# Reordered prologue with piecewise first tiles, relocated small loads, and a split fp32 tail for the last row group

A Trainium2 kernel in raw Bass, reviewed for correctness before it was run.

## The reference

~~~python
import numpy as np
import jax
import jax.numpy as jnp
def _softmax(x, axis=-1):
    return jax.nn.softmax(x, axis=axis)
def _gelu(x):
    return jax.nn.gelu(x, approximate=True)
def _silu(x):
    return jax.nn.silu(x)
def _sigmoid(x):
    return jax.nn.sigmoid(x)
def _layernorm(x, axis=-1, eps=1e-05):
    m = jnp.mean(x, axis=axis, keepdims=True)
    v = jnp.var(x, axis=axis, keepdims=True)
    return (x - m) / jnp.sqrt(v + eps)
def _scatter_add(tgt, idx, src, axis=0):
    return tgt.at[idx].add(src)
def _segment_sum(src, seg, n):
    return jax.ops.segment_sum(src, seg, n)
kernel_name = 'mk_adj_preln_d1_adj_r2_4c57ce'
def setup_inputs(seed: int=0):
    np.random.seed(seed)
    _w = jnp.asarray
    def _rec_inputs():
        import jax
        import jax.numpy as jnp
        _gk = jax.random.key(seed)
        x = -0.0005207 + 1.001 * jax.random.normal(jax.random.fold_in(_gk, 1), (4096, 128), jnp.float32)
        _a = jax.random.bernoulli(jax.random.fold_in(_gk, 2), 0.00390625, (4096, 4096))
        _a = jnp.logical_or(_a, jnp.eye(4096, dtype=bool))
        _af = _a.astype(jnp.float32)
        _af = _af * jax.random.uniform(jax.random.fold_in(_gk, 3), (4096, 4096), jnp.float32, 0.05, 1)
        adj = _af
        return (x, adj)
    x, adj = _rec_inputs()
    def _L0_gnn_setup():
        import jax, jax.numpy as jnp
        import numpy as np
        N = 4096
        D = 128
        L = 3
        def _cxin_conv(x, a, eps, W, b):
            ax = a @ x
            h = ax + (1.0 + eps[0]) * ax
            for i in range(L):
                h = jax.nn.relu(h @ W[i].T + b[i])
            return h
        key = jax.random.key(seed)
        ks = jax.random.split(key, 8)
        s = 1.0 / np.sqrt(D)
        return {'x1': jax.random.normal(ks[0], (N, D), jnp.float32), 'x2': jax.random.normal(ks[1], (N, D), jnp.float32), 'G1': jax.random.uniform(ks[2], (N, N), jnp.float32), 'G2': jax.random.uniform(ks[3], (N, N), jnp.float32), 'eps1': jnp.zeros((1,), jnp.float32), 'eps2': jnp.zeros((1,), jnp.float32), 'W1': jax.random.normal(ks[4], (L, D, D), jnp.float32) * s, 'b1': jnp.zeros((L, D), jnp.float32), 'W2': jax.random.normal(ks[5], (L, D, D), jnp.float32) * s, 'b2': jnp.zeros((L, D), jnp.float32), 'Wm': jax.random.normal(ks[6], (D, 2 * D), jnp.float32) * (1.0 / np.sqrt(2 * D)), 'bm': jnp.zeros((D,), jnp.float32)}
    _L0_gnn_all = _L0_gnn_setup()
    _L0_gnn_in = {k: v for k, v in _L0_gnn_all.items() if k in ('x2', 'eps1', 'eps2', 'W1', 'b1', 'W2', 'b2', 'Wm', 'bm')}
    del _L0_gnn_all
    return {'x': x, 'adj': adj, 'L0_gnn_x2': _L0_gnn_in['x2'], 'L0_gnn_eps1': _L0_gnn_in['eps1'], 'L0_gnn_eps2': _L0_gnn_in['eps2'], 'L0_gnn_W1': _L0_gnn_in['W1'], 'L0_gnn_b1': _L0_gnn_in['b1'], 'L0_gnn_W2': _L0_gnn_in['W2'], 'L0_gnn_b2': _L0_gnn_in['b2'], 'L0_gnn_Wm': _L0_gnn_in['Wm'], 'L0_gnn_bm': _L0_gnn_in['bm']}
def reference(x, adj, L0_gnn_x2, L0_gnn_eps1, L0_gnn_eps2, L0_gnn_W1, L0_gnn_b1, L0_gnn_W2, L0_gnn_b2, L0_gnn_Wm, L0_gnn_bm):
    import jax
    import jax.numpy as jnp
    def _L0_gnn_ref(x1, x2, G1, G2, eps1, eps2, W1, b1, W2, b2, Wm, bm):
        import jax, jax.numpy as jnp
        import numpy as np
        N = 4096
        D = 128
        L = 3
        def _cxin_conv(x, a, eps, W, b):
            ax = a @ x
            h = ax + (1.0 + eps[0]) * ax
            for i in range(L):
                h = jax.nn.relu(h @ W[i].T + b[i])
            return h
        out1 = _cxin_conv(x1, G1, eps1, W1, b1)
        out2 = _cxin_conv(x2, G2, eps2, W2, b2)
        merged = jnp.concatenate((out1, out2), axis=1)
        return merged @ Wm.T + bm
    h = jnp.maximum(_layernorm(x, axis=-1), 0.0)
    x = x + _L0_gnn_ref(h, L0_gnn_x2, adj, adj, L0_gnn_eps1, L0_gnn_eps2, L0_gnn_W1, L0_gnn_b1, L0_gnn_W2, L0_gnn_b2, L0_gnn_Wm, L0_gnn_bm)
    return x
_drawn_inputs = setup_inputs
def setup_inputs(seed=0):
    import zlib
    import numpy as np
    out = dict(_drawn_inputs(seed))
    spreads = {'L0_gnn_b1': (0.0, 0.301), 'L0_gnn_b2': (0.0, 0.302), 'L0_gnn_bm': (0.0, 0.1)}
    factors = {}
    for name, (base, spread) in spreads.items():
        noise = np.random.default_rng([zlib.crc32(name.encode()), seed]).standard_normal(out[name].shape)
        drawn = base * np.exp(spread * noise) if base else spread * noise
        out[name] = jnp.asarray(drawn.astype(out[name].dtype))
    for name, factor in factors.items():
        out[name] = (out[name] * factor).astype(out[name].dtype)
    return out
~~~

## The kernel before

This version passed the check below.

~~~python
from contextlib import ExitStack
import concourse.bass as bass
from concourse import mybir
F32 = mybir.dt.float32
F32R = mybir.dt.float32r
ALU = mybir.AluOpType
ACT = mybir.ActivationFunctionType
P = 128
ROWS = 512
KB_TILE = 4
RING = 4
STAGE = 2
LAYERS = 3
LN_EPS = 1e-5
X2, H = 0, 1
def gnn_kernel(nc, adj_tiles, x, x2, x_t, weights_t, biases, eps, out_t):
    GROUPS, TILES = adj_tiles.shape[0], adj_tiles.shape[1]
    KBS = TILES * KB_TILE
    TILE_COLS = KB_TILE * ROWS
    CHUNK = KB_TILE * P
    MATS = 2 * LAYERS + 2
    EVACS = 2 * (LAYERS + 1)
    assert x.shape == (P, KBS * P) and GROUPS * ROWS == x_t.shape[1] and TILES % RING == 0
    with ExitStack() as ctx:
        def sb(name, shape, dt=F32):
            return ctx.enter_context(nc.sbuf_tensor(name, shape, dt))
        def bank(name):
            return ctx.enter_context(nc.psum_tensor(name, [P, ROWS], F32))
        def sem(name):
            return ctx.enter_context(nc.semaphore(name))
        adj_raw = sb("adj_raw", [P, RING, TILE_COLS])
        adj_hi = sb("adj_hi", [P, RING, TILE_COLS], F32R)
        adj_lo = sb("adj_lo", [P, RING, TILE_COLS], F32R)
        feat_hi = sb("feat_hi", [P, 2, KBS * P], F32R)
        feat_lo = sb("feat_lo", [P, 2, KBS * P], F32R)
        x2_raw = sb("x2_raw", [P, STAGE, CHUNK])
        x_raw = sb("x_raw", [P, STAGE, CHUNK])
        x_norm = sb("x_norm", [P, CHUNK])
        stats = sb("stats", [P, KB_TILE, 6])
        mean_var = sb("mean_var", [P, KB_TILE, 2])
        variance = sb("variance", [P, KB_TILE])
        root = sb("root", [P, KB_TILE])
        root_inv = sb("root_inv", [P, KB_TILE])
        half_quot = sb("half_quot", [P, KB_TILE])
        std = sb("std", [P, KB_TILE])
        rstd = sb("rstd", [P, KB_TILE])
        w_raw = sb("w_raw", [P, MATS * P])
        w_hi = sb("w_hi", [P, MATS * P], F32R)
        w_lo = sb("w_lo", [P, MATS * P], F32R)
        bias = sb("bias", [P, 2 * LAYERS + 1])
        eps_sb = sb("eps_sb", [P, 2])
        agg_scale = sb("agg_scale", [P, 2])
        act_hi = sb("act_hi", [P, 2, ROWS], F32R)
        act_lo = sb("act_lo", [P, 2, ROWS], F32R)
        act_full = sb("act_full", [P, 2, ROWS])
        x_res = sb("x_res", [P, ROWS])
        y_sb = sb("y_sb", [P, ROWS])
        acc = [bank("acc_x2"), bank("acc_h")]
        layer_ps = [[bank(f"layer_ps{i}{b}") for b in (X2, H)] for i in range(2)]
        merge_ps = bank("merge_ps")
        adj_landed = [sem(f"adj_landed{s}") for s in range(RING)]
        x2_landed = [sem(f"x2_landed{s}") for s in range(STAGE)]
        x_landed = [sem(f"x_landed{s}") for s in range(STAGE)]
        w_landed = sem("w_landed")
        small_landed = sem("small_landed")
        adj_hi_done = sem("adj_hi_done")
        adj_lo_done = sem("adj_lo_done")
        tile_used = sem("tile_used")
        x2_hi_done = sem("x2_hi_done")
        x2_lo_done = sem("x2_lo_done")
        h_hi_done = sem("h_hi_done")
        h_lo_done = sem("h_lo_done")
        stats_done = sem("stats_done")
        moments_done = sem("moments_done")
        variance_done = sem("variance_done")
        root_done = sem("root_done")
        std_step = sem("std_step")
        norm_done = sem("norm_done")
        w_hi_done = sem("w_hi_done")
        w_lo_done = sem("w_lo_done")
        scale_part = sem("scale_part")
        scale_done = sem("scale_done")
        acc_done = [sem("acc_x2_done"), sem("acc_h_done")]
        layer_done = sem("layer_done")
        merge_done = sem("merge_done")
        act_hi_done = sem("act_hi_done")
        act_lo_done = sem("act_lo_done")
        act_full_done = sem("act_full_done")
        y_done = sem("y_done")
        res_in_y_out = sem("res_in_y_out")
        def mat(w, i):
            return w[:, i * P:(i + 1) * P]
        def layer_mat(i, b):
            return i if b == H else LAYERS + i
        def layer_bias(i, b):
            return bias[:, layer_mat(i, b):layer_mat(i, b) + 1]
        def chunk(feat, b, c):
            return feat[:, b, c * CHUNK:(c + 1) * CHUNK]
        def uses(g, t):
            return g * (TILES // RING) + t // RING + 1
        block = ctx.enter_context(nc.Block())
        @block.sync
        def _(sp):
            def load_tile(g, t, reused):
                if reused:
                    sp.wait_ge(adj_lo_done, g * TILES + (t - RING + 1))
                sp.dma_start(adj_raw[:, t % RING, :], adj_tiles[g, t]).then_inc(adj_landed[t % RING], 16)
            for c in range(TILES):
                if c >= STAGE:
                    sp.wait_ge(x2_hi_done, c - STAGE + 1)
                    sp.wait_ge(x2_lo_done, c - STAGE + 1)
                sp.dma_start(x2_raw[:, c % STAGE, :], x2[:, c * CHUNK:(c + 1) * CHUNK]).then_inc(x2_landed[c % STAGE], 16)
                load_tile(0, c, c >= RING)
                if c >= STAGE:
                    sp.wait_ge(norm_done, c - STAGE + 1)
                sp.dma_start(x_raw[:, c % STAGE, :], x[:, c * CHUNK:(c + 1) * CHUNK]).then_inc(x_landed[c % STAGE], 16)
            with sp.Fori(1, GROUPS) as g:
                for t in range(TILES):
                    load_tile(g, t, True)
        @block.gpsimd
        def _(pool):
            pool.dma_start(eps_sb[:, :], eps.to_broadcast([P, 2])).then_inc(small_landed, 16)
            pool.dma_start(bias[:, :], biases).then_inc(small_landed, 16)
            pool.dma_start(w_raw[:, :], weights_t).then_inc(w_landed, 16)
            for c in range(TILES):
                pool.wait_ge(x2_landed[c % STAGE], 16 * (c // STAGE + 1))
                pool.wait_ge(x2_hi_done, c + 1)
                pool.tensor_tensor(chunk(feat_lo, X2, c), x2_raw[:, c % STAGE, :], chunk(feat_hi, X2, c),
                                   ALU.subtract).then_inc(x2_lo_done, 1)
        @block.scalar
        def _(act):
            def split_tile(g, t, reused):
                act.wait_ge(adj_landed[t % RING], 16 * uses(g, t))
                if reused:
                    act.wait_ge(tile_used, g * TILES + (t - RING + 1))
                act.activation(adj_hi[:, t % RING, :], adj_raw[:, t % RING, :], ACT.Copy).then_inc(adj_hi_done, 1)
            def take_aggregate(g, b):
                act.wait_ge(acc_done[b], g + 1)
                act.activation(act_full[:, b, :], acc[b][:, :], ACT.Copy,
                               scale=agg_scale[:, b:b + 1]).then_inc(act_full_done, 1)
            def take_layer(g, i, b):
                act.wait_ge(layer_done, g * (2 * LAYERS) + (2 * i + b + 1))
                act.activation(act_full[:, b, :], layer_ps[i % 2][b][:, :], ACT.Relu,
                               bias=layer_bias(i, b)).then_inc(act_full_done, 1)
            def rows(g):
                return bass.ds(g * ROWS, ROWS)
            def load_residual(g):
                act.dma_start(x_res[:, :], x_t[:, rows(g)]).then_inc(res_in_y_out, 16)
            def store(g):
                act.wait_ge(y_done, g + 1)
                act.dma_start(out_t[:, rows(g)], y_sb[:, :]).then_inc(res_in_y_out, 16)
            load_residual(0)
            for c in range(TILES):
                act.wait_ge(x2_landed[c % STAGE], 16 * (c // STAGE + 1))
                act.activation(chunk(feat_hi, X2, c), x2_raw[:, c % STAGE, :], ACT.Copy).then_inc(x2_hi_done, 1)
                act.wait_ge(variance_done, c + 1)
                act.activation(root[:, :], variance[:, :], ACT.Sqrt).then_inc(root_done, 1)
                split_tile(0, c, c >= RING)
                act.wait_ge(norm_done, c + 1)
                act.activation(chunk(feat_hi, H, c), x_norm[:, :], ACT.Relu).then_inc(h_hi_done, 1)
                if c == 0:
                    act.wait_ge(small_landed, 32)
                    act.wait_ge(w_landed, 16)
                    act.activation(w_hi[:, :], w_raw[:, :], ACT.Copy).then_inc(w_hi_done, 1)
            act.wait_ge(scale_done, 2)
            with act.Fori(1, GROUPS) as g:
                for t in range(TILES):
                    split_tile(g, t, True)
                    if t == 1:
                        for b in (X2, H):
                            take_aggregate(g - 1, b)
                    if 3 <= t < 3 + LAYERS:
                        for b in (X2, H):
                            take_layer(g - 1, t - 3, b)
                store(g - 1)
                load_residual(g)
            for b in (X2, H):
                take_aggregate(GROUPS - 1, b)
            for i in range(LAYERS):
                for b in (X2, H):
                    take_layer(GROUPS - 1, i, b)
            store(GROUPS - 1)
            act.wait_ge(res_in_y_out, 16 * 2 * GROUPS)
        @block.vector
        def _(dve):
            def split_tile(g, t, reused):
                dve.wait_ge(adj_hi_done, g * TILES + (t + 1))
                if reused:
                    dve.wait_ge(tile_used, g * TILES + (t - RING + 1))
                dve.tensor_tensor(adj_lo[:, t % RING, :], adj_raw[:, t % RING, :], adj_hi[:, t % RING, :],
                                  ALU.subtract).then_inc(adj_lo_done, 1)
            def split_activations(g, i):
                for b in (X2, H):
                    dve.wait_ge(act_full_done, g * EVACS + (2 * i + b + 1))
                    dve.tensor_copy(act_hi[:, b, :], act_full[:, b, :]).then_inc(act_hi_done, 1)
                    dve.wait_ge(act_hi_done, g * EVACS + (2 * i + b + 1))
                    dve.tensor_tensor(act_lo[:, b, :], act_full[:, b, :], act_hi[:, b, :],
                                      ALU.subtract).then_inc(act_lo_done, 1)
            def residual(g):
                dve.wait_ge(merge_done, g + 1)
                dve.wait_ge(res_in_y_out, 16 * (2 * g + 1))
                dve.scalar_tensor_tensor(out=y_sb[:, :], in0=merge_ps[:, :], scalar=bias[:, 2 * LAYERS:2 * LAYERS + 1],
                                         in1=x_res[:, :], op0=ALU.add, op1=ALU.add).then_inc(y_done, 1)
            dve.wait_ge(small_landed, 32)
            for n, b in enumerate((H, X2)):
                dve.tensor_scalar(agg_scale[:, b:b + 1], eps_sb[:, n:n + 1], 1.0, 1.0, ALU.add,
                                  ALU.add).then_inc(scale_done, 1)
            for c in range(TILES):
                dve.wait_ge(x_landed[c % STAGE], 16 * (c // STAGE + 1))
                xc = x_raw[:, c % STAGE, :]
                for k in range(KB_TILE):
                    dve.bn_stats(stats[:, k, :], xc[:, k * P:(k + 1) * P]).then_inc(stats_done, 1)
                dve.wait_ge(stats_done, KB_TILE * (c + 1))
                for k in range(KB_TILE):
                    dve.bn_aggr(mean_var[:, k, :], stats[:, k, :]).then_inc(moments_done, 1)
                dve.wait_ge(moments_done, KB_TILE * (c + 1))
                dve.tensor_scalar(variance[:, :], mean_var[:, :, 1], LN_EPS, None, ALU.add).then_inc(variance_done, 1)
                split_tile(0, c, c >= RING)
                dve.wait_ge(root_done, c + 1)
                dve.reciprocal(root_inv[:, :], root[:, :]).then_inc(std_step, 1)
                dve.wait_ge(std_step, 4 * c + 1)
                dve.scalar_tensor_tensor(out=half_quot[:, :], in0=variance[:, :], scalar=0.5, in1=root_inv[:, :],
                                         op0=ALU.mult, op1=ALU.mult).then_inc(std_step, 1)
                dve.wait_ge(std_step, 4 * c + 2)
                dve.scalar_tensor_tensor(out=std[:, :], in0=root[:, :], scalar=0.5, in1=half_quot[:, :],
                                         op0=ALU.mult, op1=ALU.add).then_inc(std_step, 1)
                dve.wait_ge(std_step, 4 * c + 3)
                dve.reciprocal(rstd[:, :], std[:, :]).then_inc(std_step, 1)
                dve.wait_ge(std_step, 4 * c + 4)
                for k in range(KB_TILE):
                    last = dve.tensor_scalar(x_norm[:, k * P:(k + 1) * P], xc[:, k * P:(k + 1) * P], mean_var[:, k, 0:1],
                                             rstd[:, k:k + 1], ALU.subtract, ALU.mult)
                last.then_inc(norm_done, 1)
                dve.wait_ge(norm_done, c + 1)
                dve.wait_ge(h_hi_done, c + 1)
                dve.scalar_tensor_tensor(out=chunk(feat_lo, H, c), in0=x_norm[:, :], scalar=0.0, in1=chunk(feat_hi, H, c),
                                         op0=ALU.max, op1=ALU.subtract).then_inc(h_lo_done, 1)
                if c == 0:
                    dve.wait_ge(w_landed, 16)
                    dve.wait_ge(w_hi_done, 1)
                    dve.tensor_tensor(w_lo[:, :], w_raw[:, :], w_hi[:, :], ALU.subtract).then_inc(w_lo_done, 1)
            with dve.Fori(1, GROUPS) as g:
                for t in range(TILES):
                    split_tile(g, t, True)
                    if t == 1:
                        split_activations(g - 1, 0)
                    if 3 <= t < 3 + LAYERS:
                        split_activations(g - 1, t - 2)
                    if t == 3 + LAYERS:
                        residual(g - 1)
            for i in range(LAYERS + 1):
                split_activations(GROUPS - 1, i)
            residual(GROUPS - 1)
        @block.tensor
        def _(pe):
            def aggregate(g, t, prologue):
                pe.wait_ge(adj_hi_done, g * TILES + (t + 1))
                for b in (X2, H):
                    if prologue:
                        pe.wait_ge((x2_hi_done, h_hi_done)[b], t + 1)
                        pe.wait_ge((x2_lo_done, h_lo_done)[b], t + 1)
                    elif t == 0:
                        pe.wait_ge(act_full_done, (g - 1) * EVACS + (b + 1))
                    for lo_tile in (False, True):
                        if lo_tile and b == X2:
                            pe.wait_ge(adj_lo_done, g * TILES + (t + 1))
                        for k in range(KB_TILE):
                            rows = (adj_lo if lo_tile else adj_hi)[:, t % RING, k * ROWS:(k + 1) * ROWS]
                            kb = t * KB_TILE + k
                            for feat in (feat_hi,) if lo_tile else (feat_hi, feat_lo):
                                mm = pe.matmul(acc[b][:, :], feat[:, b, kb * P:(kb + 1) * P], rows,
                                               start=(kb == 0 and not lo_tile and feat is feat_hi),
                                               stop=(kb == KBS - 1 and lo_tile))
                    if t == TILES - 1:
                        mm.then_inc(acc_done[b], 1)
                    if b == H and t < TILES - 1:
                        mm.then_inc(tile_used, 1)
                if t == TILES - 1:
                    pe.wait_ge(acc_done[H], g + 1)
                    pe.nop().then_inc(tile_used, 1)
            def product(out, terms):
                parts = [(mat(w, i), a[:, b, :]) for w, a in ((w_hi, act_hi), (w_lo, act_hi), (w_hi, act_lo))
                         for i, b in terms]
                for n, (w, a) in enumerate(parts):
                    mm = pe.matmul(out[:, :], w, a, start=(n == 0), stop=(n == len(parts) - 1))
                return mm
            def layer(g, i):
                for b in (X2, H):
                    pe.wait_ge(act_lo_done, g * EVACS + (2 * i + b + 1))
                    product(layer_ps[i % 2][b], [(layer_mat(i, b), b)]).then_inc(layer_done, 1)
            def merge(g):
                pe.wait_ge(act_lo_done, g * EVACS + EVACS)
                product(merge_ps, [(2 * LAYERS + 1, X2), (2 * LAYERS, H)]).then_inc(merge_done, 1)
            for t in range(TILES):
                aggregate(0, t, True)
            pe.wait_ge(w_hi_done, 1)
            pe.wait_ge(w_lo_done, 1)
            with pe.Fori(1, GROUPS) as g:
                for t in range(TILES):
                    aggregate(g, t, False)
                    if 1 <= t < 1 + LAYERS:
                        layer(g - 1, t - 1)
                    if t == 1 + LAYERS:
                        merge(g - 1)
            for i in range(LAYERS):
                layer(GROUPS - 1, i)
            merge(GROUPS - 1)
def kernel(x, adj, L0_gnn_x2, L0_gnn_eps1, L0_gnn_eps2, L0_gnn_W1, L0_gnn_b1, L0_gnn_W2, L0_gnn_b2, L0_gnn_Wm,
           L0_gnn_bm):
    import numpy as np
    import concourse.bacc as bacc
    from concourse.bass_utils import run_bass_kernel_spmd
    x, adj, x2 = np.asarray(x), np.asarray(adj), np.asarray(L0_gnn_x2)
    n, d = x.shape
    groups, tiles = n // ROWS, n // (P * KB_TILE)
    adj_tiles = np.ascontiguousarray(
        adj.reshape(groups, ROWS, P, tiles, KB_TILE).transpose(0, 3, 2, 4, 1)).reshape(groups, tiles, P, KB_TILE * ROWS)
    w1, w2, wm = np.asarray(L0_gnn_W1), np.asarray(L0_gnn_W2), np.asarray(L0_gnn_Wm)
    weights_t = np.concatenate([w.T for w in w1] + [w.T for w in w2] + [wm[:, :d].T, wm[:, d:].T], axis=1)
    biases = np.concatenate([np.asarray(L0_gnn_b1).T, np.asarray(L0_gnn_b2).T, np.asarray(L0_gnn_bm)[:, None]], axis=1)
    eps = np.concatenate([np.asarray(L0_gnn_eps1), np.asarray(L0_gnn_eps2)])[None, :]
    arrays = {
        "adj_tiles": adj_tiles,
        "x": np.ascontiguousarray(x).reshape(P, -1),
        "x2": np.ascontiguousarray(x2).reshape(P, -1),
        "x_t": np.ascontiguousarray(x.T),
        "weights_t": np.ascontiguousarray(weights_t),
        "biases": np.ascontiguousarray(biases),
        "eps": np.ascontiguousarray(eps),
    }
    nc = bacc.Bacc("TRN2", target_bir_lowering=False, num_devices=1)
    args = [nc.dram_tensor(name, a.shape, mybir.dt.from_np(a.dtype), kind="ExternalInput").ap()
            for name, a in arrays.items()]
    args.append(nc.dram_tensor("y_t", (d, n), F32, kind="ExternalOutput").ap())
    gnn_kernel(nc, *args)
    r = run_bass_kernel_spmd(nc, [arrays], core_ids=[0])
    return np.ascontiguousarray(r.results[0]["y_t"].T)
~~~

## The change

The change shortens the two ends of the kernel. At the start, the first two adjacency tiles are loaded, split and multiplied in smaller pieces, feature work is issued earlier, VectorE takes the first x2 chunk, and the weight, bias and eps loads move to the ScalarE queue behind the urgent loads. At the end, the last row group drops the hi/lo split: ScalarE evacuates the x2 branch and VectorE the h branch, and TensorE multiplies plain fp32 weights and activations. The steady loop over the middle groups is meant to keep its old dependencies.

~~~diff
--- before.py
+++ after.py
@@ -11,15 +11,18 @@
 RING = 4
 STAGE = 2
 LAYERS = 3
 LN_EPS = 1e-5
+POOL_FROM = 1
 X2, H = 0, 1
 def gnn_kernel(nc, adj_tiles, x, x2, x_t, weights_t, biases, eps, out_t):
     GROUPS, TILES = adj_tiles.shape[0], adj_tiles.shape[1]
     KBS = TILES * KB_TILE
     TILE_COLS = KB_TILE * ROWS
     CHUNK = KB_TILE * P
     MATS = 2 * LAYERS + 2
+    PIECES = {0: KB_TILE, 1: 2}
+    EARLY = [(t, p) for t, n in PIECES.items() for p in range(n - 1)]
     EVACS = 2 * (LAYERS + 1)
     assert x.shape == (P, KBS * P) and GROUPS * ROWS == x_t.shape[1] and TILES % RING == 0
     with ExitStack() as ctx:
         def sb(name, shape, dt=F32):
@@ -58,14 +61,17 @@
         acc = [bank("acc_x2"), bank("acc_h")]
         layer_ps = [[bank(f"layer_ps{i}{b}") for b in (X2, H)] for i in range(2)]
         merge_ps = bank("merge_ps")
         adj_landed = [sem(f"adj_landed{s}") for s in range(RING)]
+        early_landed = [sem(f"early_landed{n}") for n in range(len(EARLY))]
         x2_landed = [sem(f"x2_landed{s}") for s in range(STAGE)]
         x_landed = [sem(f"x_landed{s}") for s in range(STAGE)]
         w_landed = sem("w_landed")
         small_landed = sem("small_landed")
         adj_hi_done = sem("adj_hi_done")
         adj_lo_done = sem("adj_lo_done")
+        early_hi_done = sem("early_hi_done")
+        early_lo_done = sem("early_lo_done")
         tile_used = sem("tile_used")
         x2_hi_done = sem("x2_hi_done")
         x2_lo_done = sem("x2_lo_done")
         h_hi_done = sem("h_hi_done")
@@ -85,8 +91,10 @@
         merge_done = sem("merge_done")
         act_hi_done = sem("act_hi_done")
         act_lo_done = sem("act_lo_done")
         act_full_done = sem("act_full_done")
+        last_layer_done = [sem("last_layer_done_x2"), sem("last_layer_done_h")]
+        last_full_done = sem("last_full_done")
         y_done = sem("y_done")
         res_in_y_out = sem("res_in_y_out")
         def mat(w, i):
             return w[:, i * P:(i + 1) * P]
@@ -97,44 +105,77 @@
         def chunk(feat, b, c):
             return feat[:, b, c * CHUNK:(c + 1) * CHUNK]
         def uses(g, t):
             return g * (TILES // RING) + t // RING + 1
+        def pieces(t):
+            n = PIECES.get(t, 1)
+            return [(p * KB_TILE // n, KB_TILE // n, EARLY.index((t, p)) if p < n - 1 else None) for p in range(n)]
         block = ctx.enter_context(nc.Block())
         @block.sync
         def _(sp):
-            def load_tile(g, t, reused):
-                if reused:
-                    sp.wait_ge(adj_lo_done, g * TILES + (t - RING + 1))
+            def load_tile(g, t):
+                sp.wait_ge(adj_lo_done, g * TILES + (t - RING + 1))
                 sp.dma_start(adj_raw[:, t % RING, :], adj_tiles[g, t]).then_inc(adj_landed[t % RING], 16)
-            for c in range(TILES):
+            def load_x2(c):
                 if c >= STAGE:
                     sp.wait_ge(x2_hi_done, c - STAGE + 1)
                     sp.wait_ge(x2_lo_done, c - STAGE + 1)
                 sp.dma_start(x2_raw[:, c % STAGE, :], x2[:, c * CHUNK:(c + 1) * CHUNK]).then_inc(x2_landed[c % STAGE], 16)
-                load_tile(0, c, c >= RING)
+            def load_x(c):
                 if c >= STAGE:
                     sp.wait_ge(norm_done, c - STAGE + 1)
                 sp.dma_start(x_raw[:, c % STAGE, :], x[:, c * CHUNK:(c + 1) * CHUNK]).then_inc(x_landed[c % STAGE], 16)
+            load_x2(0)
+            for t in range(TILES):
+                for k, n, early in pieces(t):
+                    if t >= RING:
+                        sp.wait_ge(adj_lo_done, t - RING + 1)
+                    cols = slice(k * ROWS, (k + n) * ROWS)
+                    sp.dma_start(adj_raw[:, t % RING, cols], adj_tiles[0, t, :, cols]).then_inc(
+                        adj_landed[t % RING] if early is None else early_landed[early], 16)
+                    if t == 0 and k == 0:
+                        load_x(0)
+                if t == 0:
+                    load_x(1)
+                    load_x2(1)
+                elif t + 1 < TILES:
+                    load_x2(t + 1)
+                    load_x(t + 1)
             with sp.Fori(1, GROUPS) as g:
                 for t in range(TILES):
-                    load_tile(g, t, True)
+                    load_tile(g, t)
         @block.gpsimd
         def _(pool):
-            pool.dma_start(eps_sb[:, :], eps.to_broadcast([P, 2])).then_inc(small_landed, 16)
-            pool.dma_start(bias[:, :], biases).then_inc(small_landed, 16)
-            pool.dma_start(w_raw[:, :], weights_t).then_inc(w_landed, 16)
-            for c in range(TILES):
+            for c in range(POOL_FROM, TILES):
                 pool.wait_ge(x2_landed[c % STAGE], 16 * (c // STAGE + 1))
                 pool.wait_ge(x2_hi_done, c + 1)
                 pool.tensor_tensor(chunk(feat_lo, X2, c), x2_raw[:, c % STAGE, :], chunk(feat_hi, X2, c),
                                    ALU.subtract).then_inc(x2_lo_done, 1)
         @block.scalar
         def _(act):
-            def split_tile(g, t, reused):
+            def split_tile(g, t):
                 act.wait_ge(adj_landed[t % RING], 16 * uses(g, t))
-                if reused:
-                    act.wait_ge(tile_used, g * TILES + (t - RING + 1))
+                act.wait_ge(tile_used, g * TILES + (t - RING + 1))
                 act.activation(adj_hi[:, t % RING, :], adj_raw[:, t % RING, :], ACT.Copy).then_inc(adj_hi_done, 1)
+            def split_piece(t, k, n, early):
+                if early is None:
+                    act.wait_ge(adj_landed[t % RING], 16 * uses(0, t))
+                else:
+                    act.wait_ge(early_landed[early], 16)
+                if t >= RING:
+                    act.wait_ge(tile_used, t - RING + 1)
+                cols = slice(k * ROWS, (k + n) * ROWS)
+                act.activation(adj_hi[:, t % RING, cols], adj_raw[:, t % RING, cols], ACT.Copy).then_inc(
+                    adj_hi_done if early is None else early_hi_done, 1)
+            def split_x2(c):
+                act.wait_ge(x2_landed[c % STAGE], 16 * (c // STAGE + 1))
+                act.activation(chunk(feat_hi, X2, c), x2_raw[:, c % STAGE, :], ACT.Copy).then_inc(x2_hi_done, 1)
+            def root_of_variance(c):
+                act.wait_ge(variance_done, c + 1)
+                act.activation(root[:, :], variance[:, :], ACT.Sqrt).then_inc(root_done, 1)
+            def split_h(c):
+                act.wait_ge(norm_done, c + 1)
+                act.activation(chunk(feat_hi, H, c), x_norm[:, :], ACT.Relu).then_inc(h_hi_done, 1)
             def take_aggregate(g, b):
                 act.wait_ge(acc_done[b], g + 1)
                 act.activation(act_full[:, b, :], acc[b][:, :], ACT.Copy,
                                scale=agg_scale[:, b:b + 1]).then_inc(act_full_done, 1)
@@ -148,46 +189,54 @@
                 act.dma_start(x_res[:, :], x_t[:, rows(g)]).then_inc(res_in_y_out, 16)
             def store(g):
                 act.wait_ge(y_done, g + 1)
                 act.dma_start(out_t[:, rows(g)], y_sb[:, :]).then_inc(res_in_y_out, 16)
-            load_residual(0)
-            for c in range(TILES):
-                act.wait_ge(x2_landed[c % STAGE], 16 * (c // STAGE + 1))
-                act.activation(chunk(feat_hi, X2, c), x2_raw[:, c % STAGE, :], ACT.Copy).then_inc(x2_hi_done, 1)
-                act.wait_ge(variance_done, c + 1)
-                act.activation(root[:, :], variance[:, :], ACT.Sqrt).then_inc(root_done, 1)
-                split_tile(0, c, c >= RING)
-                act.wait_ge(norm_done, c + 1)
-                act.activation(chunk(feat_hi, H, c), x_norm[:, :], ACT.Relu).then_inc(h_hi_done, 1)
-                if c == 0:
-                    act.wait_ge(small_landed, 32)
-                    act.wait_ge(w_landed, 16)
-                    act.activation(w_hi[:, :], w_raw[:, :], ACT.Copy).then_inc(w_hi_done, 1)
+            split_x2(0)
+            for t in range(TILES):
+                for n, piece in enumerate(pieces(t)):
+                    split_piece(t, *piece)
+                    if t == 0 and n == 0:
+                        root_of_variance(0)
+                if t == 0:
+                    split_h(0)
+                    split_x2(1)
+                if t + 1 < TILES:
+                    if t > 0:
+                        split_x2(t + 1)
+                    root_of_variance(t + 1)
+                    split_h(t + 1)
+                if t == 1:
+                    act.dma_start(eps_sb[:, :], eps.to_broadcast([P, 2])).then_inc(small_landed, 16)
+                    act.dma_start(bias[:, :], biases).then_inc(small_landed, 16)
+                    act.dma_start(w_raw[:, :], weights_t).then_inc(w_landed, 16)
+                    load_residual(0)
+            act.wait_ge(w_landed, 16)
+            act.activation(w_hi[:, :], w_raw[:, :], ACT.Copy).then_inc(w_hi_done, 1)
+            act.wait_ge(small_landed, 32)
             act.wait_ge(scale_done, 2)
             with act.Fori(1, GROUPS) as g:
                 for t in range(TILES):
-                    split_tile(g, t, True)
+                    split_tile(g, t)
                     if t == 1:
                         for b in (X2, H):
                             take_aggregate(g - 1, b)
                     if 3 <= t < 3 + LAYERS:
                         for b in (X2, H):
                             take_layer(g - 1, t - 3, b)
                 store(g - 1)
                 load_residual(g)
-            for b in (X2, H):
-                take_aggregate(GROUPS - 1, b)
+            take_aggregate(GROUPS - 1, X2)
             for i in range(LAYERS):
-                for b in (X2, H):
-                    take_layer(GROUPS - 1, i, b)
+                act.wait_ge(last_layer_done[X2], i + 1)
+                act.activation(act_full[:, X2, :], layer_ps[i % 2][X2][:, :], ACT.Relu,
+                               bias=layer_bias(i, X2)).then_inc(act_full_done, 1)
             store(GROUPS - 1)
             act.wait_ge(res_in_y_out, 16 * 2 * GROUPS)
         @block.vector
         def _(dve):
-            def split_tile(g, t, reused):
+            def split_tile(g, t):
                 dve.wait_ge(adj_hi_done, g * TILES + (t + 1))
-                if reused:
-                    dve.wait_ge(tile_used, g * TILES + (t - RING + 1))
+                dve.wait_ge(tile_used, g * TILES + (t - RING + 1))
                 dve.tensor_tensor(adj_lo[:, t % RING, :], adj_raw[:, t % RING, :], adj_hi[:, t % RING, :],
                                   ALU.subtract).then_inc(adj_lo_done, 1)
             def split_activations(g, i):
                 for b in (X2, H):
@@ -200,23 +249,32 @@
                 dve.wait_ge(merge_done, g + 1)
                 dve.wait_ge(res_in_y_out, 16 * (2 * g + 1))
                 dve.scalar_tensor_tensor(out=y_sb[:, :], in0=merge_ps[:, :], scalar=bias[:, 2 * LAYERS:2 * LAYERS + 1],
                                          in1=x_res[:, :], op0=ALU.add, op1=ALU.add).then_inc(y_done, 1)
-            dve.wait_ge(small_landed, 32)
-            for n, b in enumerate((H, X2)):
-                dve.tensor_scalar(agg_scale[:, b:b + 1], eps_sb[:, n:n + 1], 1.0, 1.0, ALU.add,
-                                  ALU.add).then_inc(scale_done, 1)
-            for c in range(TILES):
+            def split_piece(t, k, n, early):
+                if early is None:
+                    dve.wait_ge(adj_hi_done, t + 1)
+                else:
+                    dve.wait_ge(early_hi_done, early + 1)
+                if t >= RING:
+                    dve.wait_ge(tile_used, t - RING + 1)
+                cols = slice(k * ROWS, (k + n) * ROWS)
+                dve.tensor_tensor(adj_lo[:, t % RING, cols], adj_raw[:, t % RING, cols], adj_hi[:, t % RING, cols],
+                                  ALU.subtract).then_inc(adj_lo_done if early is None else early_lo_done, 1)
+            def split_x2(c):
+                dve.wait_ge(x2_hi_done, c + 1)
+                dve.tensor_tensor(chunk(feat_lo, X2, c), x2_raw[:, c % STAGE, :], chunk(feat_hi, X2, c),
+                                  ALU.subtract).then_inc(x2_lo_done, 1)
+            def moments(c):
                 dve.wait_ge(x_landed[c % STAGE], 16 * (c // STAGE + 1))
-                xc = x_raw[:, c % STAGE, :]
                 for k in range(KB_TILE):
-                    dve.bn_stats(stats[:, k, :], xc[:, k * P:(k + 1) * P]).then_inc(stats_done, 1)
-                dve.wait_ge(stats_done, KB_TILE * (c + 1))
+                    dve.bn_stats(stats[:, k, :], x_raw[:, c % STAGE, k * P:(k + 1) * P]).then_inc(stats_done, 1)
                 for k in range(KB_TILE):
+                    dve.wait_ge(stats_done, KB_TILE * c + k + 1)
                     dve.bn_aggr(mean_var[:, k, :], stats[:, k, :]).then_inc(moments_done, 1)
                 dve.wait_ge(moments_done, KB_TILE * (c + 1))
                 dve.tensor_scalar(variance[:, :], mean_var[:, :, 1], LN_EPS, None, ALU.add).then_inc(variance_done, 1)
-                split_tile(0, c, c >= RING)
+            def normalise(c):
                 dve.wait_ge(root_done, c + 1)
                 dve.reciprocal(root_inv[:, :], root[:, :]).then_inc(std_step, 1)
                 dve.wait_ge(std_step, 4 * c + 1)
                 dve.scalar_tensor_tensor(out=half_quot[:, :], in0=variance[:, :], scalar=0.5, in1=root_inv[:, :],
@@ -227,58 +285,94 @@
                 dve.wait_ge(std_step, 4 * c + 3)
                 dve.reciprocal(rstd[:, :], std[:, :]).then_inc(std_step, 1)
                 dve.wait_ge(std_step, 4 * c + 4)
                 for k in range(KB_TILE):
-                    last = dve.tensor_scalar(x_norm[:, k * P:(k + 1) * P], xc[:, k * P:(k + 1) * P], mean_var[:, k, 0:1],
+                    cols = slice(k * P, (k + 1) * P)
+                    last = dve.tensor_scalar(x_norm[:, cols], x_raw[:, c % STAGE, cols], mean_var[:, k, 0:1],
                                              rstd[:, k:k + 1], ALU.subtract, ALU.mult)
                 last.then_inc(norm_done, 1)
+            def split_h(c):
                 dve.wait_ge(norm_done, c + 1)
                 dve.wait_ge(h_hi_done, c + 1)
                 dve.scalar_tensor_tensor(out=chunk(feat_lo, H, c), in0=x_norm[:, :], scalar=0.0, in1=chunk(feat_hi, H, c),
                                          op0=ALU.max, op1=ALU.subtract).then_inc(h_lo_done, 1)
-                if c == 0:
-                    dve.wait_ge(w_landed, 16)
-                    dve.wait_ge(w_hi_done, 1)
-                    dve.tensor_tensor(w_lo[:, :], w_raw[:, :], w_hi[:, :], ALU.subtract).then_inc(w_lo_done, 1)
+            split_x2(0)
+            for t in range(TILES):
+                for n, piece in enumerate(pieces(t)):
+                    split_piece(t, *piece)
+                    if t == 0 and n == 0:
+                        moments(0)
+                    if t == 0 and n == 1:
+                        normalise(0)
+                if t == 0:
+                    split_h(0)
+                if t + 1 < TILES:
+                    if t + 1 < POOL_FROM:
+                        split_x2(t + 1)
+                    moments(t + 1)
+                    normalise(t + 1)
+                    split_h(t + 1)
+            dve.wait_ge(w_hi_done, 1)
+            dve.tensor_tensor(w_lo[:, :], w_raw[:, :], w_hi[:, :], ALU.subtract).then_inc(w_lo_done, 1)
+            dve.wait_ge(small_landed, 32)
+            for n, b in enumerate((H, X2)):
+                dve.tensor_scalar(agg_scale[:, b:b + 1], eps_sb[:, n:n + 1], 1.0, 1.0, ALU.add,
+                                  ALU.add).then_inc(scale_done, 1)
             with dve.Fori(1, GROUPS) as g:
                 for t in range(TILES):
-                    split_tile(g, t, True)
+                    split_tile(g, t)
                     if t == 1:
                         split_activations(g - 1, 0)
                     if 3 <= t < 3 + LAYERS:
                         split_activations(g - 1, t - 2)
                     if t == 3 + LAYERS:
                         residual(g - 1)
-            for i in range(LAYERS + 1):
-                split_activations(GROUPS - 1, i)
+            dve.wait_ge(acc_done[H], GROUPS)
+            dve.tensor_scalar(act_full[:, H, :], acc[H][:, :], agg_scale[:, H:H + 1], None,
+                              ALU.mult).then_inc(last_full_done, 1)
+            for i in range(LAYERS):
+                dve.wait_ge(last_layer_done[H], i + 1)
+                dve.tensor_scalar(act_full[:, H, :], layer_ps[i % 2][H][:, :], layer_bias(i, H), 0.0,
+                                  ALU.add, ALU.max).then_inc(last_full_done, 1)
             residual(GROUPS - 1)
         @block.tensor
         def _(pe):
-            def aggregate(g, t, prologue):
+            def add_blocks(b, t, k, n, lo_tile):
+                for kb in range(t * KB_TILE + k, t * KB_TILE + k + n):
+                    col = kb % KB_TILE * ROWS
+                    rows = (adj_lo if lo_tile else adj_hi)[:, t % RING, col:col + ROWS]
+                    for feat in (feat_hi,) if lo_tile else (feat_hi, feat_lo):
+                        mm = pe.matmul(acc[b][:, :], feat[:, b, kb * P:(kb + 1) * P], rows,
+                                       start=(kb == 0 and not lo_tile and feat is feat_hi),
+                                       stop=(kb == KBS - 1 and lo_tile))
+                return mm
+            def aggregate_first(t):
+                pe.wait_ge(x2_hi_done, t + 1)
+                pe.wait_ge(x2_lo_done, t + 1)
+                for k, n, early in pieces(t):
+                    pe.wait_ge(*((adj_hi_done, t + 1) if early is None else (early_hi_done, early + 1)))
+                    add_blocks(X2, t, k, n, False)
+                    pe.wait_ge(*((adj_lo_done, t + 1) if early is None else (early_lo_done, early + 1)))
+                    mm = add_blocks(X2, t, k, n, True)
+                if t == TILES - 1:
+                    mm.then_inc(acc_done[X2], 1)
+                pe.wait_ge(h_hi_done, t + 1)
+                pe.wait_ge(h_lo_done, t + 1)
+                add_blocks(H, t, 0, KB_TILE, False)
+                add_blocks(H, t, 0, KB_TILE, True).then_inc(acc_done[H] if t == TILES - 1 else tile_used, 1)
+            def aggregate(g, t):
                 pe.wait_ge(adj_hi_done, g * TILES + (t + 1))
-                for b in (X2, H):
-                    if prologue:
-                        pe.wait_ge((x2_hi_done, h_hi_done)[b], t + 1)
-                        pe.wait_ge((x2_lo_done, h_lo_done)[b], t + 1)
-                    elif t == 0:
-                        pe.wait_ge(act_full_done, (g - 1) * EVACS + (b + 1))
-                    for lo_tile in (False, True):
-                        if lo_tile and b == X2:
-                            pe.wait_ge(adj_lo_done, g * TILES + (t + 1))
-                        for k in range(KB_TILE):
-                            rows = (adj_lo if lo_tile else adj_hi)[:, t % RING, k * ROWS:(k + 1) * ROWS]
-                            kb = t * KB_TILE + k
-                            for feat in (feat_hi,) if lo_tile else (feat_hi, feat_lo):
-                                mm = pe.matmul(acc[b][:, :], feat[:, b, kb * P:(kb + 1) * P], rows,
-                                               start=(kb == 0 and not lo_tile and feat is feat_hi),
-                                               stop=(kb == KBS - 1 and lo_tile))
-                    if t == TILES - 1:
-                        mm.then_inc(acc_done[b], 1)
-                    if b == H and t < TILES - 1:
-                        mm.then_inc(tile_used, 1)
+                if t == 0:
+                    pe.wait_ge(act_full_done, (g - 1) * EVACS + 1)
+                add_blocks(X2, t, 0, KB_TILE, False)
+                pe.wait_ge(adj_lo_done, g * TILES + (t + 1))
+                mm = add_blocks(X2, t, 0, KB_TILE, True)
                 if t == TILES - 1:
-                    pe.wait_ge(acc_done[H], g + 1)
-                    pe.nop().then_inc(tile_used, 1)
+                    mm.then_inc(acc_done[X2], 1)
+                if t == 0:
+                    pe.wait_ge(act_full_done, (g - 1) * EVACS + 2)
+                add_blocks(H, t, 0, KB_TILE, False)
+                add_blocks(H, t, 0, KB_TILE, True).then_inc(acc_done[H] if t == TILES - 1 else tile_used, 1)
             def product(out, terms):
                 parts = [(mat(w, i), a[:, b, :]) for w, a in ((w_hi, act_hi), (w_lo, act_hi), (w_hi, act_lo))
                          for i, b in terms]
                 for n, (w, a) in enumerate(parts):
@@ -291,21 +385,33 @@
             def merge(g):
                 pe.wait_ge(act_lo_done, g * EVACS + EVACS)
                 product(merge_ps, [(2 * LAYERS + 1, X2), (2 * LAYERS, H)]).then_inc(merge_done, 1)
             for t in range(TILES):
-                aggregate(0, t, True)
-            pe.wait_ge(w_hi_done, 1)
+                aggregate_first(t)
+            pe.wait_ge(acc_done[H], 1)
+            pe.nop().then_inc(tile_used, 1)
             pe.wait_ge(w_lo_done, 1)
             with pe.Fori(1, GROUPS) as g:
                 for t in range(TILES):
-                    aggregate(g, t, False)
+                    aggregate(g, t)
                     if 1 <= t < 1 + LAYERS:
                         layer(g - 1, t - 1)
                     if t == 1 + LAYERS:
                         merge(g - 1)
+                pe.wait_ge(acc_done[H], g + 1)
+                pe.nop().then_inc(tile_used, 1)
+            def last_operands_ready(i):
+                return ((act_full_done, (GROUPS - 1) * EVACS + i + 1), (last_full_done, i + 1))
             for i in range(LAYERS):
-                layer(GROUPS - 1, i)
-            merge(GROUPS - 1)
+                for b in (X2, H):
+                    pe.wait_ge(*last_operands_ready(i)[b])
+                    pe.matmul(layer_ps[i % 2][b][:, :], mat(w_raw, layer_mat(i, b)), act_full[:, b, :],
+                              start=True, stop=True).then_inc(last_layer_done[b], 1)
+            for b in (X2, H):
+                pe.wait_ge(*last_operands_ready(LAYERS)[b])
+                mm = pe.matmul(merge_ps[:, :], mat(w_raw, 2 * LAYERS + (b == X2)), act_full[:, b, :],
+                               start=(b == X2), stop=(b == H))
+            mm.then_inc(merge_done, 1)
 def kernel(x, adj, L0_gnn_x2, L0_gnn_eps1, L0_gnn_eps2, L0_gnn_W1, L0_gnn_b1, L0_gnn_W2, L0_gnn_b2, L0_gnn_Wm,
            L0_gnn_bm):
     import numpy as np
     import concourse.bacc as bacc
~~~

## The check

The check is the build for the chip, then a run in the instruction-level simulator with its race detector on. The run must end, and the outputs must be finite and agree with the reference within bounds. The ways it can end:

A. it passes
B. a data race: two accesses to the same memory (SBUF, PSUM or DRAM) that nothing orders, a PSUM bank conflict among them
C. a semaphore race: a wait that different increments can meet, or an increment or clear that is not ordered with a wait and can change what the wait sees
D. deadlock or hang: instructions wait on each other for ever, whether the build finds the cycle, the simulator stops, or the run times out
E. NaN or inf turns up in an output or on the way
F. wrong values: finite, but they differ from the reference by more than the check allows
G. a read of memory that was never written or still holds another tile's data, or an access out of bounds
H. the build refuses the kernel: no space, an operand or instruction that the hardware rules do not allow, or a check of the builder such as low-precision accumulation
I. the chip stops the program with an error

## The review, before the run

Sizes: GROUPS = 8, TILES = 8, KBS = 32, EVACS = 8. `EARLY` is [(0,0),(0,1),(0,2),(1,0)], so tile 0 has pieces of 1 block, tile 1 has pieces of 2, and later tiles are whole.

**Piecewise tiles.** Each early piece has its own `early_landed` semaphore, and the last piece uses `adj_landed`, which therefore still counts one per tile and agrees with `uses(0, t)`. ScalarE raises `early_hi_done` to 3 in tile 0 and to 4 in tile 1. VectorE and TensorE wait for `early + 1`, in the same order. Slot 0 is reloaded for tile 4 after `adj_lo_done` >= 1. The last piece raises that, so in-order VectorE and ScalarE cover the earlier pieces. The old code already relied on this with `last.then_inc(norm_done, 1)`. `adj_hi` and `adj_lo` reuse waits on `tile_used`, raised after the H blocks.

**Accumulation.** `start` is true only at block 0, hi by hi. `stop` is true only at block 31 in the lo pass. `col = kb % KB_TILE * ROWS` gives the right columns, and the two accumulators have separate banks.

**`x2_lo_done`, now raised by two engines.** This is the place that deserves the least trust. VectorE raises it for chunk 0 and GpSimd for chunks 1 to 7. A wait for 1 would be ambiguous if GpSimd could go first.

It cannot. GpSimd's first subtract waits `x2_hi_done` >= 2. ScalarE issues `split_x2(1)` after `split_h(0)`, which waits `norm_done` >= 1. VectorE raises that after its own `split_x2(0)`. The increments are totally ordered, and the waits in `load_x2` and `aggregate_first` see the right writer.

**Prologue deadlock.** ScalarE does piece 0, then `root_of_variance(0)`. VectorE does piece 0, then `moments(0)`, so the root is released. Piece 1 follows, then `normalise(0)`, which frees `split_h(0)`. Later, `moments(t+1)` needs x chunk t+1, which SP issues behind waits for x2 and norm counts of t. Those are reached at least one trip earlier. At t = 4, ScalarE needs `tile_used` >= 1, which tile 0 supplies. No cycle was found.

**LayerNorm scratch.** `stats`, `mean_var`, `variance`, `root` and `x_norm` are rewritten only after `split_h(c)`, which follows `root_done`, `norm_done` and `h_hi_done`. The finer `stats_done` wait, 4c + k + 1, matches one increment per `bn_stats`. `std_step` still counts four per chunk.

**Small loads.** `w_hi` follows `w_landed`, and `w_lo` follows `w_hi_done`. TensorE's wait on `w_lo_done` covers raw, hi and lo. `scale_done` needs `small_landed`, which depends only on DMAs already issued. `residual(0)` still sees 16 on `res_in_y_out`, and the final wait is still 256.

**Middle loop.** The nop after `acc_done[H]` keeps `tile_used` at 8 per group. Accumulator reuse still waits for `(g - 1) * EVACS + 1` and `+ 2`.

**Tail counts.** `act_full_done` is 56 on entry. ScalarE adds 4, and TensorE waits for 57, 58, 59 and 60. VectorE raises `last_full_done` to 4, and TensorE waits for 1 to 4. `last_layer_done[b]` reaches 3 on each branch. `merge_done` reaches 8, as `residual(7)` requires.

**Tail hazards.** ScalarE's write of `act_full[X2]` follows `store(6)`, after VectorE's group 6 reads. Writing `layer_ps[0][H]` waits directly only on VectorE, but TensorE has already waited for 57, which follows ScalarE's last read of that bank. `merge_ps` is rewritten after `last_full_done` >= 3, later than `residual(6)`. Each `act_full` rewrite waits for the matmul that read it. ScalarE and VectorE read different banks.

**Numerics and legality.** Both tail operands are fp32, the output is one 512-column bank, and fp32 should be no less accurate than three split products. Add then max is bias then ReLU. Matrices 7 and 6 pair with X2 and H as before. The new `tensor_scalar` calls take at most one PSUM tensor. SBUF, about 198 KiB per partition, and the seven banks are unchanged.

Chances: A 90%, B 2%, C 3%, D 2%, E 0.5%, F 1%, G 0.5%, H 1%, I 0%.

Forecast: A.

## The result

The version passed the check.

## Which parts matter

Each of these was run through the same check:

- the change without its part at lines 256 to 307 (from `def aggregate(g, t, prologue):`) of the kernel before: deadlocked ("DeadlockException: Deadlock detected! / simulate(): machine quiescent with 46 timeline(s) still parked — deadlock: /   core 0 I-1340: parked on DeviceAcquire { device: Engine { engine: PE, component: WAIT_STAGE }, role: OTHER, parts: DeviceParts { mask: 65535, mode: 0 } }")

## Why

The left-out run replaces the whole new TensorE program, from `add_blocks` to the final `merge_done`, with the old one, and it deadlocks. The rest of the kernel stays new. The old prologue does not wait on `early_hi_done` or `early_lo_done`, but every count that the old prologue and middle loop wait for is still reached by the new engines, so by counting the mismatch sits in the tail.

In code order, the old TensorE leaves its loop and enters `layer(GROUPS - 1, i)`. Its first wait is for `act_lo_done` at 7 * 8 + 1 = 57. Only `split_activations` raises that semaphore, and VectorE now calls it only inside `Fori`: 7 trips of 4 calls of 2 increments, which is 56.

ScalarE, after its loop, runs `take_aggregate(GROUPS - 1, X2)` and then waits for `last_layer_done[X2]` at 1. VectorE writes `act_full[:, H, :]`, raises `last_full_done` to 1 and waits for `last_layer_done[H]` at 1. The old TensorE code has no line that raises `last_layer_done`. All three engines stop. The message names the PE engine and its `WAIT_STAGE`, but no semaphore, so this reading comes from the counts.

The new TensorE tail closes the circle. `last_operands_ready` waits for 57 to 60 on `act_full_done`, which stands at 56 after the loop and gets four more increments, and for 1 to 4 on `last_full_done`. Each layer product raises its branch of `last_layer_done`. With ScalarE and VectorE converted and TensorE left old, the kernel hangs, as the run shows.

**Tail reuse.** `merge_ps` was last read by `residual(6)`. ScalarE's `store(g - 1)` in the last trip waits for `y_done` at 7, and only later does ScalarE raise `act_full_done` to 57, so the new merge follows that read. For `layer_ps[0][H]`, VectorE waited for `act_full_done` at 56 before its first `last_full_done`, so even that wait alone covers ScalarE's last read.

**`agg_scale` on VectorE.** VectorE now reads a pointer scalar that it wrote itself. The Trainium skill's page "VectorE: DVE Perf Modes" reports stale reads when nothing stands between two such instructions. Here ScalarE passes `act.wait_ge(scale_done, 2)` before it splits any tile of group 1, and VectorE waits for those splits, long before the tail.

**Pieces.** Every early piece has its own `early_landed` semaphore. The Trainium skill's page "DMA: Bandwidth & Descriptors" says that two DMAs in flight on one semaphore can fill each other's count. One shared semaphore with waits for 16, 32 and 48 would have been open to that (not run).

**`x2_lo_done`.** VectorE must raise it to 1 before GpSimd can add. GpSimd waits for `x2_hi_done` at 2, ScalarE runs `split_x2(1)` after `split_h(0)`, and that waits for `norm_done`, which VectorE raises after its own `split_x2(0)`. Swapping `split_x2(1)` with `split_h(0)` alone would keep the order, because ScalarE's earlier `root_of_variance(0)` waits for `variance_done`, which VectorE also raises after `split_x2(0)`. With `split_x2(1)` moved ahead of `root_of_variance(0)` too, either engine could meet the wait for 1, and `load_x2(2)` could overwrite a slot still being read (not run).

**`tile_used`.** Seven H passes and the nop give 8 per group. Tile 3 of group g waits for 8g, so the nop is needed; `pe.wait_ge(acc_done[H], g + 1)` before it makes it follow the last matmul's completion.

The evidence does not isolate the prologue order, the shared semaphore or the small loads. It shows no margin for the fp32 tail, only that the outputs stayed within bounds.

## On a chip

The pass leaves open whether the reordered prologue and the shorter tail are faster on a chip, and how the chip's plain fp32 matmul compares with the three split products in accuracy. Nothing shown settles either point.

## The review in hindsight

The forecast was right. The deciding step was the paragraph on tail counts: `act_full_done` is 56 on entry, ScalarE adds 4, TensorE waits for 57 to 60, `last_full_done` reaches 4 and `last_layer_done` reaches 3 on each branch. The run with the old TensorE program deadlocks, by the counts at the point where one side of them is missing, so that was the place where the change could most plainly hang.

The `x2_lo_done` argument is sound: it followed the increments through `x2_hi_done` and `norm_done` and did not rest on likely timing. No run tested it separately.

There is a real gap. The review did not follow `agg_scale[:, H:H + 1]`, which VectorE now both writes and reads. The order holds through `scale_done` and ScalarE's later tile splits, but the review left that unproved.

## What to carry to other kernels

When the end of a pipeline moves to new semaphores, list for every wait the lines that still raise it and count to the last trip; here, keeping the old TensorE program against the new ScalarE and VectorE tails ended in a deadlock. When a transfer is cut into pieces that are in flight together and each piece is waited for on its own, give each piece its own semaphore. When a second engine starts to raise an existing semaphore, prove the order of the two engines' increments from waits in the code.
